# A change to a kernel

A Trainium2 kernel in raw Bass. Each change is traced through the code before it is run; then its result is given, and at the end why.

## The inputs

The reference program's inputs, by name, type and shape:

~~~text
x: float32 [4, 512, 512]
fside_BxSx1_0: float32 [4, 512, 1]
cond_2048: float32 [4, 512]
L1_cond_ada_w: float32 [512, 3072]
L1_cond_ada_b: float32 [3072]
L1_cond_qkv_w: float32 [512, 6144]
L1_cond_qkv_b: float32 [6144]
L1_cond_out_w: float32 [2048, 512]
L1_cond_out_b: float32 [512]
L1_cond_ffn_w1: float32 [512, 2048]
L1_cond_ffn_b1: float32 [2048]
L1_cond_ffn_w2: float32 [2048, 512]
L1_cond_ffn_b2: float32 [512]
~~~

## The kernel

This version passes the check below. Parts that the changes do not touch are left out, as marked.

~~~python
from contextlib import ExitStack
import numpy as np
import concourse.bass as bass
from concourse import mybir
F32 = mybir.dt.float32
F32R = mybir.dt.float32r
I32 = mybir.dt.int32
U16 = mybir.dt.uint16
BF16 = mybir.dt.bfloat16
F16 = mybir.dt.float16
ALU = mybir.AluOpType
ACT = mybir.ActivationFunctionType
AX = mybir.AxisListType
P = 128
B, T, D = 4, 512, 512
H, DH = 16, 128
F = 2048
KTOP = 5120
EPS = 1e-6
SCALE = DH ** -0.5
C = D // P
NT = T // P
KC = F // P
HALF = 1024
QUAD = 4
NHALF = 48
NQKV = 24
NUNIT = 12
STEPS = 32
LEVEL = 16
NCOUNT = T * T // P // 2
EXACT = "counts up to 2048 are exact in float16"
FIRST_TOTAL = 5
HEAD_STEPS = H - FIRST_TOTAL
ROWS = (slice(0, T // 2), slice(T // 2, T))
Y_PIECES = C + 1
LNS = 3
BANKS = {"out": (7, 4, 5, 6, 7), "mlp_out": (4, 5, 6, 7)}
TOP_BIT = float(1 << (LEVEL - 1))
COLS = {}
_at = 0
for _name, _n in (("bq", H), ("bk", H), ("bv", H), ("ob", C), ("b1", KC), ("b2", C),
                  ("ada_b", 6 * C), ("s", B * NT), ("cond", C * B)):
    COLS[_name] = (_at, _at + _n)
    _at += _n
NCOLS = _at
def bisection_slots():
    places = [("out", u, r) for u in range(1, 4) for r in range(4)][2:-4]
    places += [("mlp_in", u, r) for u in range(4) for r in range(4) if (u or r == 3) and (u < 3 or r)]
    places += [("mlp_out", u, r) for u in range(4) for r in range(4)]
    del places[LEVEL - HEAD_STEPS]
    return {place: HEAD_STEPS + n for n, place in enumerate(places[:STEPS - HEAD_STEPS])}
SLOTS = bisection_slots()
RANK_SLOT = ("mlp_out", 1, 1)
LN1_SLOT = ("mlp_out", 3, 1)
ADA_STEP = 8
def places():
    place = {}
    for q in range(QUAD):
        for j in range(2):
            place[v_half(q, j)] = (0, j)
    for h in range(H):
        place[qk_half(h)] = (1, h % 2)
    for unit in range(NUNIT):
        for j in range(2):
            place[unit_half(unit, j)] = (unit % 2, j)
    return place
def v_half(q, j):
    return j if q == 0 else 4 + 6 * (q - 1) + j
def qk_half(h):
    if h < 2:
        return 2 + h
    if h < 14:
        return 4 + 6 * ((h - 2) // 4) + 2 + (h - 2) % 4
    return 24 + h - 14
def unit_half(unit, j):
    return 22 + j if unit == 0 else NQKV + 2 * unit + j
PLACE = places()
PLACES = [(region, half) for region in range(2) for half in range(2)]
def turns():
    turn, uses = {}, dict.fromkeys(PLACES, 0)
    for n in range(NHALF):
        turn[n] = uses[PLACE[n]]
        uses[PLACE[n]] += 1
    return turn, uses
TURN, USES = turns()
def is_first(b):
    return isinstance(b, int) and b == 0
def block_kernel(nc, x, cond, weights, ada_w, cols, out):
    ctx = ExitStack()
    with ctx:
        here = [(nc.sbuf_base + 31) // 32 * 32]
        def at(name, shape, dt, offset):
            return nc.alloc_sbuf_tensor_at(name, shape, dt, offset=offset)
        def room(nbytes):
            offset = here[0]
            here[0] += (nbytes + 31) // 32 * 32
            assert here[0] <= nc.sbuf_usable_end, here[0]
            return offset
        def new(name, shape, dt):
            n = 4 if dt in (F32, F32R, I32) else 2
            for s in shape[1:]:
                n *= s
            return at(name, shape, dt, room(n))
        xm = new("xm", [P, NT, D], F32)
        adj = new("adj", [P, NT, D], F32)
# ... lines 107 to 113 left out
        act_at = room(2 * KC * T * 4)
        act = at("act", [P, 2, KC, T], F32R, act_at)
        adaw = at("adaw", [P, C, 6 * D], F32, act_at)
        prob_at = room(NT * T * 4)
        prob = at("prob", [P, NT, T], F32, prob_at)
        xr = at("xr", [P, NT, D], F32, prob_at)
        pt_at = room(2 * NT * T * 4)
        probT = at("probT", [P, 2, NT, T], F32R, pt_at)
        low = at("low", [P, NT * T], F32, pt_at)
        eqm = at("eqm", [P, NT * T], BF16, pt_at + NT * T * 4)
        gtm = at("gtm", [P, NT * T], BF16, pt_at + NT * T * 6)
        v_at = room(2 * 2 * NT * T * 4)
        v = at("v", [P, 2, 2, NT, QUAD * DH], F32R, v_at)
        yT = at("yT", [P, C, T], F32, v_at)
        z = at("z", [P, NT, D], F32, v_at + 8192)
        x2 = at("x2", [P, NT, D], F32, v_at + 16384)
        tmp = at("tmp", [P, 4, T], F32, v_at + 24576)
        tb = new("tb", [P, T], F32)
        flip = tb[:, :].bitcast(I32)
        passed_v = tb[:, :].bitcast(BF16)
        passed_s = new("passed_s", [P, NCOUNT], BF16)
        small = new("small", [P, NCOLS], F32)
        ident = new("ident", [P, P], F32)
        ones = new("ones", [P, P], F16)
        minus_half = new("minus_half", [P, P], F16)
        before = new("before", [P, P], F16)
        ada = new("ada", [P, 6 * C, B], F32)
        ada1 = new("ada1", [P, 2 * C], F32)
        ada2 = new("ada2", [P, 4 * C], F32)
        scur = new("scur", [P, NT], F32)
        rowmax = new("rowmax", [P, NT], F32)
        nbias = new("nbias", [P, NT], F32)
        nxmax = new("nxmax", [P, NT], F32)
        nxsum = new("nxsum", [P, NT], F32)
        rowsum = new("rowsum", [P, NT], F32)
        rinv = new("rinv", [P, NT], F32)
        stats = new("stats", [P, NT, 2, 6], F32)
        meanvar = new("meanvar", [P, NT, 2], F32)
        var = new("var", [P, NT], F32)
        std = new("std", [P, NT], F32)
        rstd = new("rstd", [P, NT], F32)
        newt = new("newt", [P, NT], F32)
        cand = new("cand", [P, 1], F32)
        step_up = new("step_up", [P, 1], F32)
        cnt_v = new("cnt_v", [P, 1], F16)
        cnt_s = new("cnt_s", [P, 1], F16)
        n_gt = new("n_gt", [P, 1], F16)
        n_eq = new("n_eq", [P, 1], F16)
        need = new("need", [P, 1], F32)
        table = new("table", [P, 1], F32)
        rank0 = new("rank0", [P, 1], F32)
        def col(name, i):
            return small[:, COLS[name][0] + i:COLS[name][0] + i + 1]
        scratch = nc.dram_tensor("split_weights", (NHALF, P, 2, HALF), F32, kind="Internal").ap()
        bank = [ctx.enter_context(nc.psum_tensor(f"bank{i}", [P, 512], F32)) for i in range(8)]
        def total(step):
            return bank[6 if step < HEAD_STEPS else 3]
        def sem(name):
            return ctx.enter_context(nc.semaphore(name))
        small_in, ada_in, xn_in, tb_in = sem("small_in"), sem("ada_in"), sem("xn_in"), sem("tb_in")
        xr_in = sem("xr_in")
        raw_in = [sem("raw_in0"), sem("raw_in1")]
        ident_zero, consts_ready = sem("ident_zero"), sem("consts_ready")
        w_hi, w_ready = sem("w_hi"), sem("w_ready")
        w_saved = {place: sem(f"w_saved{place[0]}{place[1]}") for place in PLACES}
# ... lines 179 to 194 left out
        cand_ready, counted_v, counted_s, total_ready = (sem("cand_ready"), sem("counted_v"),
                                                         sem("counted_s"), sem("total_ready"))
# ... lines 197 to 201 left out
        STORE_CREDIT = 16
# ... lines 203 to 206 left out
        def seq(view, b):
            return view[b] if isinstance(b, int) else view[bass.ds(b, 1)].rearrange("a p n -> (a p) n")
        def wait_apart(eng, signal, value):
            eng.wait_ge(signal, value)
            eng.sem_inc(waits_met, 1)
        def w_place(n):
            region, half = PLACE[n]
            return w[:, region, :, half * HALF:(half + 1) * HALF].bitcast(F32)
        def w_wait(eng, b, n):
            if is_first(b):
                eng.wait_ge(w_ready, n + 1)
            else:
                eng.wait_ge(w_in[PLACE[n]], b * (16 * USES[PLACE[n]]) + 16 * (TURN[n] + 1))
        @block.sync
        def _(sp):
            def save_split(n):
                sp.wait_ge(w_ready, n + 1)
                sp.dma_start(scratch[n], w_place(n)).then_inc(w_saved[PLACE[n]], 16)
            def load_raw(lo, hi):
                for n in range(lo, hi):
                    if n >= 2:
                        sp.wait_ge(w_ready, n - 1)
                    sp.dma_start(wraw[:, n % 2, :], weights[n]).then_inc(raw_in[n % 2], 16)
                    if n >= 2:
                        save_split(n - 2)
            def load_split(b, n, freed, count):
                wait_apart(sp, freed, count)
                sp.dma_start(w_place(n), scratch[n]).then_inc(w_in[PLACE[n]], 16)
            def load_v(b, q):
                for j in range(2):
                    if q:
                        load_split(b, v_half(q, j), v_done, b * H + QUAD * q)
                    else:
                        load_split(b, v_half(q, j), y2_done, b * C + (Y2_CREDIT - 1))
            def load_qk(b, h):
                if h >= 2:
                    load_split(b, qk_half(h), k_done, b * H + (h - 1))
                else:
                    load_split(b, qk_half(h), y2_done, b * C + Y2_CREDIT)
# ... lines 246 to 258 left out
            def load_x(b):
                sp.dma_start(rank, seq(x_seq, b)).then_inc(xn_in, 16)
                row = cond[b:b + 1, :] if isinstance(b, int) else cond[bass.ds(b, 1), :]
                sp.dma_start(tb[:, :], row.to_broadcast([P, T])).then_inc(tb_in, 16)
            def load_x_again(b):
                sp.dma_start(xr[:, :, :].rearrange("p i d -> p (i d)"), seq(x_seq, b)).then_inc(xr_in, 16)
            def store(b):
                wait_apart(sp, out_ready, b + 1)
                sp.dma_start(seq(out_seq, b), x2[:, :, :].rearrange("p i d -> p (i d)"))\
                    .then_inc(out_stored, 16)
            def first_sequence():
                load_raw(0, 4)
                wait_apart(sp, xm_ready, 1)
                load_x(1)
                load_raw(4, NQKV + 6)
                wait_apart(sp, pt_done, H * NT)
                load_x_again(1)
                load_raw(NQKV + 6, NHALF)
                save_split(NHALF - 2)
                save_split(NHALF - 1)
                for place in PLACES:
                    sp.wait_ge(w_saved[place], 16 * USES[place])
            def sequence(b, last=False):
                load_v(b, 0)
                load_qk(b, 0)
# ... lines 284 to 299 left out
                for u in range(3, NUNIT):
                    load_unit(b, u)
            sp.sem_inc(out_stored, STORE_CREDIT)
            for place in PLACES:
                sp.sem_inc(w_in[place], 16 * USES[place])
            sp.dma_start(small[:, :], cols).then_inc(small_in, 16)
            load_x(0)
            for c in range(C):
                sp.dma_start(adaw[:, c, :], ada_w[c * P:(c + 1) * P, :]).then_inc(ada_in, 16)
            load_x_again(0)
            first_sequence()
            with sp.Fori(1, B - 1) as b:
                sequence(b)
            sequence(B - 1, last=True)
            store(B - 1)
            sp.wait_ge(out_stored, 16 * B + STORE_CREDIT)
        @block.gpsimd
        def _(pool):
            minus_inf = pool.to_reg(float("-inf"))
            nc.gpsimd.memset(ident[:, :], 0.0).then_inc(ident_zero, 1)
            nc.gpsimd.memset(ones[:, :], 1.0).then_inc(ident_zero, 1)
            nc.gpsimd.memset(minus_half[:, :], -0.5).then_inc(consts_ready, 1)
            pool.wait_ge(ident_zero, 2)
            nc.gpsimd.affine_select(out=ident[:, :], in_=ident[:, :], compare_op=ALU.not_equal, fill=1.0,
                                    base=0, pattern=[[-1, P]], channel_multiplier=1).then_inc(consts_ready, 1)
            nc.gpsimd.affine_select(out=before[:, :], in_=ones[:, :], compare_op=ALU.is_gt, fill=0.0,
                                    base=0, pattern=[[1, P]], channel_multiplier=-1).then_inc(consts_ready, 1)
            def clear_diagonal(t):
                wait_apart(pool, adj_ready, t + 1)
                nc.gpsimd.affine_select(out=adj[:, :, :], in_=adj[:, :, :], compare_op=ALU.not_equal,
                                        fill=minus_inf, base=0, pattern=[[-1, NT], [1, T]],
                                        channel_multiplier=-NT).then_inc(diag_done, 1)
            def split_lo(n):
                region, half = PLACE[n]
                span = slice(half * HALF, (half + 1) * HALF)
                pool.wait_ge(w_hi, n + 1)
                nc.gpsimd.tensor_tensor(w[:, region, 1, span], wraw[:, n % 2, :],
                                        w[:, region, 0, span].bitcast(F32), ALU.subtract)\
                    .then_inc(w_ready, 1)
            def add_greater(t):
                pool.wait_ge(xr_in, t * 16 + 16)
                x_rows = xr[:, :, :].rearrange("p i d -> p (i d)")
                pool.wait_ge(ties_counted, t + 1)
                nc.gpsimd.tensor_tensor(x_rows, x_rows, gtm[:, :], ALU.add).then_inc(x_gt_ready, 1)
            def first_sequence():
                for n in range(NHALF):
                    if n == unit_half(NUNIT - 1, 0):
                        add_greater(1)
                    if n == qk_half(5):
                        clear_diagonal(1)
                    split_lo(n)
            clear_diagonal(0)
            add_greater(0)
            first_sequence()
            with pool.Fori(1, B - 1) as b:
                clear_diagonal(b + 1)
                add_greater(b + 1)
        @block.scalar
        def _(act_e):
            def topk_exp(t):
                for i in range(NT):
                    act_e.wait_ge(xmax_ready, t * NT + (i + 1))
                    ins = nc.scalar.activation(adj[:, i, :], adj[:, i, :], ACT.Exp, bias=nxmax[:, i:i + 1],
                                               accum_out=nxsum[:, i:i + 1])
                ins.then_inc(xexp_done, 1)
            def topk_count(t, step):
                src = keys16[:, NCOUNT:, 1] if step < LEVEL else low[:, NCOUNT:]
                act_e.wait_ge(cand_ready, t * STEPS + (step + 1))
                with nc.allow_low_precision(reason=EXACT):
                    nc.scalar.activation(passed_s[:, :], src, ACT.Sign, bias=cand[:, :], scale=-1.0,
                                         accum_out=cnt_s[:, :]).then_inc(counted_s, 1)
            def ln_root(k, lo=0, hi=NT):
                act_e.wait_ge(var_ready, k + 1)
                nc.scalar.activation(std[:, lo:hi], var[:, lo:hi], ACT.Sqrt).then_inc(std_ready, 1)
            def ln_hi(k, shift, scale1, rows=slice(0, T)):
                for c in range(C):
                    act_e.wait_ge(zt_done, k * C + (c + 1))
                    nc.scalar.activation(tmp[:, c, rows], bank[c][:, rows], ACT.Identity,
                                         bias=shift[:, c:c + 1], scale=scale1[:, c:c + 1]).then_inc(xt_full, 1)
                    nc.scalar.activation(xT[:, 0, c, rows], bank[c][:, rows], ACT.Identity,
                                         bias=shift[:, c:c + 1], scale=scale1[:, c:c + 1]).then_inc(xt_hi, 1)
            def split_hi(b, n, freed, count):
                if not is_first(b):
                    return
                region, half = PLACE[n]
                act_e.wait_ge(freed, count)
                if TURN[n]:
                    act_e.wait_ge(w_saved[PLACE[n]], 16 * TURN[n])
                act_e.wait_ge(raw_in[n % 2], 16 * (n // 2 + 1))
                nc.scalar.copy(w[:, region, 0, half * HALF:(half + 1) * HALF], wraw[:, n % 2, :])\
                    .then_inc(w_hi, 1)
            def split_v(b, q, *halves_of_it):
                for j in halves_of_it or (0, 1):
                    if q:
                        split_hi(b, v_half(q, j), v_done, b * H + QUAD * q)
                    else:
                        split_hi(b, v_half(q, j), y2_done, b * C + (Y2_CREDIT - 1))
            def split_qk(b, h):
                if h >= 2:
                    split_hi(b, qk_half(h), k_done, b * H + (h - 1))
                else:
                    split_hi(b, qk_half(h), y2_done, b * C + Y2_CREDIT)
# ... lines 402 to 414 left out
            def v_part(b, idx):
                act_e.wait_ge(v_done, b * H + (idx + 1))
                if idx == QUAD:
                    act_e.wait_ge(out_stored, b * 16 + STORE_CREDIT)
                bk = bank[4 + idx] if idx < 4 else bank[7]
                nc.scalar.copy(v[:, (idx // 4) % 2, 0, idx % 4, :], bk[:, :]).then_inc(v_hi, 1)
            def qk_part(b, h):
                act_e.wait_ge(q_done, b * H + (h + 1))
                nc.scalar.activation(qk[:, 0, 0, :], bank[4 if h else 1][:, :], ACT.Identity,
                                     bias=col("bq", h))\
                    .then_inc(q_hi, 1)
                act_e.wait_ge(k_done, b * H + (h + 1))
                nc.scalar.activation(qk[:, 1, 0, :], bank[5 if h else 2][:, :], ACT.Identity,
                                     bias=col("bk", h))\
                    .then_inc(k_hi, 1)
            def head(b, h, last):
                for i in range(NT):
                    if h == 0 and i == 1:
                        split_v(b, 1, 1)
                    act_e.wait_ge(nbias_ready, b * (H * NT) + (h * NT + i + 1))
                    nc.scalar.activation(prob[:, i, :], bank[i][:, :], ACT.Exp, bias=nbias[:, i:i + 1],
                                         scale=SCALE, accum_out=rowsum[:, i:i + 1]).then_inc(exp_done, 1)
# ... lines 437 to 442 left out
                for j in range(NT):
                    act_e.wait_ge(pt_done, b * (H * NT) + (h * NT + j + 1))
                    nc.scalar.copy(probT[:, 0, j, :], bank[j][:, :]).then_inc(pt_hi, 1)
                if FIRST_TOTAL <= h + 1 and not last:
# ... lines 447 to 451 left out
                refill(b, h, 0)
                act_e.wait_ge(pv_done, b * H + (h + 1))
                nc.scalar.activation(act[:, 0, h, :], bank[6][:, :], ACT.Identity, bias=col("bv", h))\
                    .then_inc(o_hi, 1)
                refill(b, h, 1)
            def refill(b, h, half):
                if h in (3, 7):
                    split_v(b, h // QUAD + 2, half)
                elif h == 11:
                    split_unit(b, 0, half)
            def sequence(b, last=False):
                split_qk(b, 0)
                split_qk(b, 1)
# ... lines 465 to 472 left out
                def next_count(place):
                    step = SLOTS.get(place)
                    if not last and step is not None and step + 1 < STEPS:
                        topk_count(b + 1, step + 1)
                split_unit(b, 2, 0)
# ... lines 478 to 491 left out
                for f in range(KC):
                    next_count(("mlp_in", f // 4, f % 4))
                    act_e.wait_ge(f_done, b * KC + (f + 1))
                    if f >= 4:
                        act_e.wait_ge(h_lo, b * KC + (f - 3))
                    nc.scalar.activation(tmp[:, f % 4, :], bank[4 + f % 4][:, :], ACT.Gelu,
                                         bias=col("b1", f)).then_inc(g_done, 1)
                    nc.scalar.activation(act[:, 0, f, :], bank[4 + f % 4][:, :], ACT.Gelu,
                                         bias=col("b1", f)).then_inc(h_hi, 1)
                    if f % 4 == 3:
                        split_unit(b, 6 + f // 4, 0)
                    elif f % 4 == 1 and f > 4:
                        split_unit(b, 5 + f // 4, 1)
                for u in range(4):
                    for r in range(4):
                        next_count(("mlp_out", u, r))
                        if r == 1 and u < 3:
                            split_unit(b, 9 + u, 1)
                        elif r == 3 and u < 2:
                            split_unit(b, 10 + u, 0)
                            if u == 1 and not last:
                                ln_root(b * LNS + LNS)
                        elif not last and (u, r) in ((2, 3), (3, 1)):
                            split_v(b + 1, 0, u - 2)
                if not last:
                    ln_hi(b * LNS + LNS, ada1[:, 0:C], ada1[:, C:2 * C])
            act_e.wait_ge(small_in, 16)
            act_e.wait_ge(consts_ready, 3)
            topk_exp(0)
            for step in range(STEPS):
                topk_count(0, step)
            split_v(0, 0)
            ln_root(0)
            ln_hi(0, ada1[:, 0:C], ada1[:, C:2 * C])
            sequence(0)
            with act_e.Fori(1, B - 1) as b:
                sequence(b)
            sequence(B - 1, last=True)
        @block.vector
        def _(dve):
            V = nc.vector
            def count(t, step):
                src = keys16[:, :NCOUNT, 1] if step < LEVEL else low[:, :NCOUNT]
                with nc.allow_low_precision(reason=EXACT):
                    V.tensor_scalar(passed_v, src, cand[:, :], None, op0=ALU.is_ge, op1=ALU.add,
                                    accum_out=cnt_v[:, :]).then_inc(counted_v, 1)
            def start_level(t, step):
                V.memset(cand[:, :], TOP_BIT - 0.5).then_inc(cand_ready, 1)
                dve.drain()
                count(t, step)
            def topk_rowmax(t):
                dve.wait_ge(xn_in, t * 16 + 16)
                for i in range(NT):
                    V.tensor_reduce(nxmax[:, i:i + 1], adj[:, i, :], AX.X, ALU.max, negate=True)\
                        .then_inc(xmax_ready, 1)
                if isinstance(t, int):
                    dve.wait_ge(small_in, 16)
                src = small[:, COLS["s"][0]:COLS["s"][1]].rearrange("p (b i) -> p b i", b=B)
                V.tensor_copy(scur[:, :], src[:, t, :] if isinstance(t, int) else
                              src[:, bass.ds(t, 1), :].rearrange("p a i -> p (a i)"))
            def topk_softmax(t):
                dve.wait_ge(xexp_done, t + 1)
                V.reciprocal(rinv[:, :], nxsum[:, :])
                dve.drain()
                for i in range(NT):
                    V.tensor_scalar(adj[:, i, :], adj[:, i, :], rinv[:, i:i + 1], float(np.float32(T ** -0.5)),
                                    ALU.mult, ALU.mult)
            def topk_adj(t):
                dve.drain()
                dve.wait_ge(tb_in, t * 16 + 16)
                for i in range(NT):
                    ins = V.scalar_tensor_tensor(adj[:, i, :], tb[:, :], scur[:, i:i + 1], adj[:, i, :],
                                                 ALU.mult, ALU.mult)
                ins.then_inc(adj_ready, 1)
            def topk_keys(t, lo, hi):
                if lo == 0:
                    dve.wait_ge(diag_done, t + 1)
                for i in range(lo, hi):
                    part = keys[:, i * T:(i + 1) * T]
                    V.tensor_scalar(flip, part, 31, -(1 << 31), ALU.arith_shift_right, ALU.bitwise_or)
                    dve.drain()
                    V.tensor_tensor(part, part, flip, ALU.bitwise_xor)
                    dve.drain()
            def topk_step(t, step):
                topk_move(t, step)
                if step % LEVEL != LEVEL - 1:
                    count(t, step + 1)
            def topk_move(t, step):
                dve.wait_ge(total_ready, t * STEPS + (step + 1))
                bit = TOP_BIT / (1 << step % LEVEL)
                V.tensor_scalar(step_up[:, :], total(step)[:, 0:1], float(KTOP - P * NCOUNT // 2) - 0.5, bit,
                                ALU.is_gt, ALU.mult)
                dve.drain()
                move = V.scalar_tensor_tensor(cand[:, :], step_up[:, :], -bit / 2, cand[:, :], ALU.add, ALU.add)
                if step % LEVEL != LEVEL - 1:
                    move.then_inc(cand_ready, 1)
                dve.drain()
                if step == LEVEL - 1:
                    V.tensor_scalar(low[:, :], keys16[:, :, 1], cand[:, :], float(1 << 17),
                                    ALU.subtract, ALU.mult)
                    dve.drain()
                    V.tensor_tensor(low[:, :], low[:, :], keys16[:, :, 0], ALU.add)
                    dve.drain()
                    start_level(t, step + 1)
                elif step == STEPS - 1:
                    with nc.allow_low_precision(reason=EXACT):
                        V.tensor_scalar(eqm[:, :], low[:, :], cand[:, :], None, op0=ALU.is_equal, op1=ALU.add,
                                        accum_out=n_eq[:, :])
                        V.tensor_scalar(gtm[:, :], low[:, :], cand[:, :], None, op0=ALU.is_gt, op1=ALU.add,
                                        accum_out=n_gt[:, :]).then_inc(ties_counted, 1)
            def topk_mask(t):
                dve.wait_ge(ranks_ready, t + 1)
                V.tensor_scalar(need[:, :], bank[3][:, 0:1], -1.0, float(KTOP), ALU.mult, ALU.add)
                V.tensor_copy(rank0[:, :], bank[3][:, 1:2])
                dve.drain()
                V.tensor_tensor_scan(rank, eqm[:, :], eqm[:, :], rank0[:, :], ALU.add, ALU.max)
                dve.drain()
                V.scalar_tensor_tensor(eqm[:, :], rank, need[:, :], eqm[:, :], ALU.is_le, ALU.mult)
                dve.drain()
                dve.wait_ge(x_gt_ready, t + 1)
                V.tensor_tensor(xm[:, :, :].rearrange("p i d -> p (i d)"),
                                xr[:, :, :].rearrange("p i d -> p (i d)"), eqm[:, :], ALU.add)\
                    .then_inc(xm_ready, 1)
                dve.drain()
            def row_stats(src, part, lo, hi, tiles=range(NT)):
                for i in tiles:
                    V.bn_stats(stats[:, i, part, :], src[:, i, lo:hi])
            def normalise(k, src, parts, lo=0, hi=NT):
                dve.drain()
                for i in range(lo, hi):
                    V.bn_aggr(meanvar[:, i, :], stats[:, i, 0:parts, :].rearrange("p a s -> p (a s)"))
                dve.drain()
                V.tensor_scalar(var[:, lo:hi], meanvar[:, lo:hi, 1], EPS, None, ALU.add).then_inc(var_ready, 1)
                dve.wait_ge(std_ready, k + 1)
                V.reciprocal(rstd[:, lo:hi], std[:, lo:hi])
                dve.drain()
                V.tensor_tensor(newt[:, lo:hi], rstd[:, lo:hi], rstd[:, lo:hi], ALU.mult)
                dve.drain()
                V.scalar_tensor_tensor(newt[:, lo:hi], newt[:, lo:hi], -0.5, var[:, lo:hi], ALU.mult, ALU.mult)
                dve.drain()
                V.scalar_tensor_tensor(rstd[:, lo:hi], newt[:, lo:hi], 1.5, rstd[:, lo:hi], ALU.add, ALU.mult)
                dve.drain()
                for i in range(lo, hi):
                    V.tensor_scalar(z[:, i, :], src[:, i, :], meanvar[:, i, 0:1], rstd[:, i:i + 1],
                                    ALU.subtract, ALU.mult).then_inc(z_ready, 1)
            def modulate_lo(k, rows=slice(0, T)):
                for c in range(C):
                    dve.wait_ge(xt_full, k * C + (c + 1))
                    dve.wait_ge(xt_hi, k * C + (c + 1))
                    V.tensor_tensor(xT[:, 1, c, rows], tmp[:, c, rows], xT[:, 0, c, rows].bitcast(F32),
                                    ALU.subtract).then_inc(xt_lo, 1)
            def v_part(b, idx):
                dve.wait_ge(v_hi, b * H + (idx + 1))
                bk = bank[4 + idx] if idx < 4 else bank[7]
                V.tensor_tensor(v[:, (idx // 4) % 2, 1, idx % 4, :], bk[:, :],
                                v[:, (idx // 4) % 2, 0, idx % 4, :].bitcast(F32), ALU.subtract).then_inc(v_lo, 1)
            def biased_lo(dst, src, bias, hi):
                return V.scalar_tensor_tensor(dst, src, bias, hi.bitcast(F32), ALU.add, ALU.subtract)
            def qk_part(b, h):
                dve.wait_ge(q_hi, b * H + (h + 1))
                biased_lo(qk[:, 0, 1, :], bank[4 if h else 1][:, :], col("bq", h), qk[:, 0, 0, :]).then_inc(q_lo, 1)
                dve.wait_ge(k_hi, b * H + (h + 1))
                biased_lo(qk[:, 1, 1, :], bank[5 if h else 2][:, :], col("bk", h), qk[:, 1, 0, :]).then_inc(k_lo, 1)
# ... lines 655 to 668 left out
            def head(b, h, last):
                tile = h * NT
                for i in range(NT + 1):
# ... lines 672 to 674 left out
                    if i:
                        dve.wait_ge(exp_done, b * (H * NT) + (tile + i))
                        V.reciprocal(rinv[:, i - 1:i], rowsum[:, i - 1:i])
                    dve.drain()
                    if i < NT:
                        V.tensor_scalar(nbias[:, i:i + 1], rowmax[:, i:i + 1], -SCALE, None, ALU.mult)\
# ... lines 681 to 698 left out
            def gate(gated, u, bias, gates, bk, rows=slice(0, T)):
                V.tensor_scalar(yT[:, u, rows], bk[:, rows], col(bias, u), gates[:, u:u + 1],
                                ALU.add, ALU.mult).then_inc(gated, 1)
            def hidden_lo(b, f):
                dve.wait_ge(h_hi, b * KC + (f + 1))
                V.tensor_tensor(act[:, 1, f, :], tmp[:, f % 4, :], act[:, 0, f, :].bitcast(F32),
                                ALU.subtract).then_inc(h_lo, 1)
            def sequence(b, last=False):
                src = ada[:, 2 * C:6 * C, b] if isinstance(b, int) else \
                    ada[:, 2 * C:6 * C, bass.ds(b, 1)].rearrange("p c a -> p (c a)")
# ... lines 709 to 715 left out
                def step_at(place):
                    if not last and place in SLOTS:
                        topk_step(b + 1, SLOTS[place])
                def attn_gate(u, half=0):
                    dve.wait_ge(y_done, b * Y_PIECES + (u + 1 + half))
                    gate(y_gated, u, "ob", ada2[:, 0:C], bank[BANKS["out"][u + half]],
                         ROWS[half] if u == C - 1 else slice(0, T))
                def mlp_gate(u):
                    dve.wait_ge(y2_done, b * C + (u + 1 + Y2_CREDIT))
                    gate(y2_gated, u, "b2", ada2[:, 3 * C:4 * C], bank[BANKS["mlp_out"][u]])
                def add_back(u, base, lo=0, hi=NT):
                    part = slice(u * P, (u + 1) * P)
                    return V.tensor_tensor(x2[:, lo:hi, part], base[:, lo:hi, part],
                                           bank[u][:, lo * P:hi * P].rearrange("p (i j) -> p i j", i=hi - lo),
                                           ALU.add)
                def attn_add(u, half=0):
                    dve.wait_ge(y_back, b * Y_PIECES + (u + 1 + half))
                    if u < C - 1:
                        return add_back(u, xm)
                    return add_back(u, xm, half * NT // 2, (half + 1) * NT // 2)
                def mlp_add(u):
                    dve.wait_ge(y2_back, b * C + (u + 1))
                    return add_back(u, x2)
# ... lines 739 to 749 left out
                attn_add(3, 0)
                dve.drain()
                row_stats(x2, 0, 0, D, range(0, NT // 2))
                normalise(b * LNS + 1, x2, 1, 0, NT // 2)
                attn_gate(3, 1)
                attn_add(3, 1).then_inc(y_added, 1)
                dve.drain()
                row_stats(x2, 0, 0, D, range(NT // 2, NT))
                modulate_lo(b * LNS + 1, ROWS[0])
                normalise(b * LNS + 2, x2, 1, NT // 2, NT)
                modulate_lo(b * LNS + 2, ROWS[1])
                V.tensor_tensor(x2[:, :, :].rearrange("p i d -> p (i d)"),
                                x2[:, :, :].rearrange("p i d -> p (i d)"),
                                xm[:, :, :].rearrange("p i d -> p (i d)"), ALU.add)
                for f in range(KC):
                    step_at(("mlp_in", f // 4, f % 4))
# ... lines 766 to 774 left out
                            mlp_add(0)
                        if u == 3 and r == 0:
                            mlp_add(1)
                            mlp_add(2).then_inc(y2_added, 1)
                        if not last and ("mlp_out", u, r) == RANK_SLOT:
                            topk_mask(b + 1)
                            next_modulation(b + 1)
                            row_stats(xm, 0, 0, D)
                            normalise(b * LNS + LNS, xm, 1)
                if not last:
                    modulate_lo(b * LNS + LNS)
                mlp_gate(3)
                mlp_add(3).then_inc(out_ready, 1)
            def next_modulation(t):
                src = ada[:, 0:2 * C, t] if isinstance(t, int) else \
                    ada[:, 0:2 * C, bass.ds(t, 1)].rearrange("p c a -> p (c a)")
                V.tensor_copy(ada1[:, :], src)
            topk_rowmax(0)
            topk_softmax(0)
            topk_adj(0)
            topk_keys(0, 0, NT)
            start_level(0, 0)
            for step in range(STEPS):
                topk_step(0, step)
            dve.wait_ge(ada_done, 1)
            ada_b = small[:, COLS["ada_b"][0]:COLS["ada_b"][1]]
            V.tensor_tensor(ada[:, :, :], bank[0][:, 0:6 * C * B].rearrange("p (m b) -> p m b", b=B),
                            ada_b.unsqueeze(2).to_broadcast([P, 6 * C, B]), ALU.add)
            dve.drain()
            for part in (1, 4):
                V.tensor_scalar(ada[:, part * C:(part + 1) * C, :], ada[:, part * C:(part + 1) * C, :],
                                1.0, None, ALU.add)
            dve.drain()
            next_modulation(0)
            topk_mask(0)
            row_stats(xm, 0, 0, D)
            normalise(0, xm, 1)
            modulate_lo(0)
            V.memset(newt[:, :], 0.0).then_inc(o_lo, 1)
            sequence(0)
            with dve.Fori(1, B - 1) as b:
                sequence(b)
            sequence(B - 1, last=True)
        @block.tensor
        def _(pe):
            def mm3(dst, w_hi_ap, w_lo_ap, x_hi_ap, x_lo_ap, first, last):
                pe.matmul(dst, w_hi_ap, x_hi_ap, start=first, stop=False)
                pe.matmul(dst, w_hi_ap, x_lo_ap, start=False, stop=False)
                return pe.matmul(dst, w_lo_ap, x_hi_ap, start=False, stop=last)
            def take_total(t, step):
                pe.wait_ge(counted_v, t * STEPS + (step + 1))
                pe.wait_ge(counted_s, t * STEPS + (step + 1))
                pe.matmul(total(step)[:, 0:1], ones[:, :], cnt_v[:, :], start=True, stop=False)
                pe.matmul(total(step)[:, 0:1], minus_half[:, :], cnt_s[:, :], start=False, stop=True)\
                    .then_inc(total_ready, 1)
            def take_ranks(t):
                pe.wait_ge(ties_counted, t + 1)
                pe.matmul(bank[3][:, 0:1], ones[:, :], n_gt[:, :], start=True, stop=True)
                pe.matmul(bank[3][:, 1:2], before[:, :], n_eq[:, :], start=True, stop=True)\
                    .then_inc(ranks_ready, 1)
            def transpose_z(k, tiles=range(NT), chunks=range(C)):
                for i in tiles:
                    pe.wait_ge(z_ready, k * NT + (i + 1))
                    for c in chunks:
                        ins = pe.transpose(bank[c][:, i * P:(i + 1) * P], z[:, i, c * P:(c + 1) * P], ident[:, :])
                        if i == tiles[-1]:
                            ins.then_inc(zt_done, 1)
            def v_mm(bk, m, c):
                part, rows = slice(c * T, (c + 1) * T), slice(m * P, (m + 1) * P)
                return mm3(bk[:, :], xT[:, 0, c, rows], xT[:, 1, c, rows], w[:, 0, 0, part], w[:, 0, 1, part],
                           c == 0, c == C - 1)
            def first_v_tiles(b):
                for c in range(C):
                    if c % 2 == 0:
                        w_wait(pe, b, v_half(0, c // 2))
                    pe.wait_ge(xt_lo, b * (LNS * C) + (c + 1))
                    for m in range(NT - 1):
                        ins = v_mm(bank[4 + m], m, c)
                        if c == C - 1:
                            ins.then_inc(v_done, 1)
            def v_tile(b, idx):
                q, m = idx // 4, idx % 4
                if idx >= QUAD:
                    pe.wait_ge(v_lo, b * H + idx)
                for c in range(C):
                    if m == 0 and c % 2 == 0:
                        w_wait(pe, b, v_half(q, c // 2))
                    ins = v_mm(bank[7], m, c)
                ins.then_inc(v_done, 1)
            def qk_proj(b, h):
                w_wait(pe, b, qk_half(h))
                for which, done in ((0, q_done), (1, k_done)):
                    bk = bank[(4 if h else 1) + which]
                    if h == 1:
                        pe.wait_ge(v_lo, b * H + (which + 1))
                    for c in range(C):
                        part = slice((h % 2) * HALF + c * 2 * P + which * P, (h % 2) * HALF + c * 2 * P + which * P + P)
                        ins = mm3(bk[:, :], w[:, 1, 0, part], w[:, 1, 1, part], xT[:, 0, c, :], xT[:, 1, c, :],
                                  c == 0, c == C - 1)
                    ins.then_inc(done, 1)
            def head(b, h, last):
                pe.wait_ge(q_lo, b * H + (h + 1))
                pe.wait_ge(k_lo, b * H + (h + 1))
                for i in range(NT):
                    rows = slice(i * P, (i + 1) * P)
                    mm3(bank[i][:, :], qk[:, 0, 0, rows], qk[:, 0, 1, rows], qk[:, 1, 0, :], qk[:, 1, 1, :],
                        True, True).then_inc(scores, 1)
                step = h - FIRST_TOTAL
                if 0 <= step < HEAD_STEPS and not last:
# ... lines 884 to 891 left out
                for j in range(NT):
                    for i in range(NT):
                        ins = pe.transpose(bank[j][:, i * P:(i + 1) * P], prob[:, i, j * P:(j + 1) * P], ident[:, :])
                    ins.then_inc(pt_done, 1)
                if h + QUAD < H:
                    v_tile(b, h + QUAD)
# ... lines 898 to 907 left out
                for j in range(NT):
                    pe.wait_ge(pt_lo, b * (H * NT) + (h * NT + j + 1))
                    part = slice(m * P, (m + 1) * P)
                    ins = mm3(bank[6][:, :], v[:, q % 2, 0, j, part], v[:, q % 2, 1, j, part],
                              probT[:, 0, j, :], probT[:, 1, j, :], j == 0, j == NT - 1)
                ins.then_inc(pv_done, 1)
            def transpose_back(b, u, gated, back, tiles=range(NT), half=0):
                per = Y_PIECES if gated is y_gated else C
                pe.wait_ge(gated, b * per + (u + 1 + half))
                for i in tiles:
                    ins = pe.transpose(bank[u][:, i * P:(i + 1) * P], yT[:, u, i * P:(i + 1) * P], ident[:, :])
                ins.then_inc(back, 1)
            def wide(b, phase, u, lo, hi, done, rows=slice(0, T), half=0):
                unit = (0 if phase == "out" else 8) + u
                for kc in range(lo, hi):
# ... lines 923 to 930 left out
                    part = slice(kc * P, (kc + 1) * P)
                    ins = mm3(bank[BANKS[phase][u + half]][:, rows], w[:, unit % 2, 0, part], w[:, unit % 2, 1, part],
                              act[:, 0, kc, rows], act[:, 1, kc, rows], kc == 0, kc == KC - 1)
                    if kc == KC - 1:
                        ins.then_inc(done, 1)
            def between(b, place, last):
                if last:
                    return
                if place in SLOTS:
                    take_total(b + 1, SLOTS[place])
                if place == RANK_SLOT:
                    take_ranks(b + 1)
                if place == LN1_SLOT:
                    pe.wait_ge(y2_added, b + 1)
                    transpose_z(b * 2 + 2)
            def mlp_in(b, last):
                def mm(f, c, rows=slice(0, T)):
                    unit = 4 + f // 4
                    part = slice(c * T + (f % 4) * P, c * T + (f % 4 + 1) * P)
                    return mm3(bank[4 + f % 4][:, rows], w[:, unit % 2, 0, part], w[:, unit % 2, 1, part],
                               xT[:, 0, c, rows], xT[:, 1, c, rows], c == 0, c == C - 1)
                for half in range(2):
                    if half:
                        transpose_z(b * 2 + 1, range(NT // 2, NT))
                    for c in range(C):
# ... lines 956 to 958 left out
                        for f in range(4):
                            ins = mm(f, c, ROWS[half])
                            if half and c == C - 1:
                                ins.then_inc(f_done, 1)
                between(b, ("mlp_in", 0, 3), last)
                for f in range(4, KC):
                    pe.wait_ge(h_hi, b * KC + (f - 3))
                    for c in range(C):
                        if f % 4 == 0 and c % 2 == 0:
                            w_wait(pe, b, unit_half(4 + f // 4, c // 2))
                        ins = mm(f, c)
                    ins.then_inc(f_done, 1)
                    between(b, ("mlp_in", f // 4, f % 4), last)
            def sequence(b, last=False):
                first_v_tiles(b)
                qk_proj(b, 0)
# ... lines 975 to 989 left out
                wide(b, "out", 3, 0, 2, y_done, ROWS[1], 1)
                transpose_back(b, 3, y_gated, y_back, range(0, NT // 2))
                wide(b, "out", 3, 2, KC, y_done, ROWS[1], 1)
                transpose_z(b * 2 + 1, range(0, NT // 2), range(0, C - 1))
                transpose_back(b, 3, y_gated, y_back, range(NT // 2, NT), 1)
                pe.wait_ge(y_added, b + 1)
                transpose_z(b * 2 + 1, range(0, NT // 2), range(C - 1, C))
                mlp_in(b, last)
                for u in range(4):
                    for r in range(4):
                        wide(b, "mlp_out", u, 4 * r, 4 * r + 4, y2_done)
                        if (u, r) == (1, 2):
                            transpose_back(b, 0, y2_gated, y2_back)
                        elif (u, r) == (3, 0):
                            transpose_back(b, 1, y2_gated, y2_back)
                            transpose_back(b, 2, y2_gated, y2_back)
                        between(b, ("mlp_out", u, r), last)
                if not last:
                    pe.wait_ge(xt_lo, b * (LNS * C) + (LNS + 1) * C)
                transpose_back(b, 3, y2_gated, y2_back)
            pe.sem_inc(y2_done, Y2_CREDIT)
            pe.wait_ge(consts_ready, 3)
            c0 = COLS["cond"][0]
            for step in range(STEPS):
                take_total(0, step)
                if step == ADA_STEP:
                    pe.wait_ge(small_in, 16)
                    pe.wait_ge(ada_in, 16 * C)
                if step >= ADA_STEP:
                    m = step - ADA_STEP
                    for c in range(C):
                        ins = pe.matmul(bank[0][:, m * B:(m + 1) * B], adaw[:, c, m * P:(m + 1) * P],
                                        small[:, c0 + c * B:c0 + (c + 1) * B], start=c == 0, stop=c == C - 1)
            ins.then_inc(ada_done, 1)
            take_ranks(0)
            transpose_z(0)
            sequence(0)
            with pe.Fori(1, B - 1) as b:
                sequence(b)
            sequence(B - 1, last=True)
def _half_units(qkv_w, out_w, w1, w2):
    n = H * DH
    q = qkv_w.reshape(C, P, 3 * n)
    def pack(a):
        return a.transpose(1, 0, 2).reshape(P, -1)
# ... lines 1035 to 1049 left out
def kernel(x, fside_BxSx1_0, cond_2048, L1_cond_ada_w, L1_cond_ada_b, L1_cond_qkv_w, L1_cond_qkv_b,
# ... lines 1051 to 1057 left out
    def columns(a):
        return a.reshape(-1, P).T
# ... lines 1060 to 1063 left out
    arrays = {"x_in": np.ascontiguousarray(x), "cond_in": np.ascontiguousarray(cond),
              "weights_in": _half_units(qkv_w, out_w, w1, w2), "ada_w_in": np.ascontiguousarray(ada_w),
              "cols_in": np.ascontiguousarray(cols)}
    nc = bacc.Bacc("TRN2", target_bir_lowering=False, num_devices=1)
    args = [nc.dram_tensor(name, a.shape, mybir.dt.from_np(a.dtype), kind="ExternalInput").ap()
            for name, a in arrays.items()]
    out = nc.dram_tensor("out", (B, T, D), F32, kind="ExternalOutput").ap()
# ... lines 1071 to 1073 left out
~~~

## The check

Each version is built for the chip and then run in the instruction-level simulator with its race detector on. The run must end, and the outputs must be finite and agree with the reference within bounds. A version can fail by a data race, a semaphore race, a deadlock, NaN or inf, wrong values, a read of memory that it has not written, or a refusal by the build. The simulator fills memory that was never written with NaN and refuses most reads of bytes that still belong to an earlier tile.

## Change 1, to the kernel above

~~~diff
--- before.py
+++ after.py
@@ -37,6 +37,9 @@
 LNS = 3
 BANKS = {"out": (7, 4, 5, 6, 7), "mlp_out": (4, 5, 6, 7)}
 TOP_BIT = float(1 << (LEVEL - 1))
+BIG = float(1 << (LEVEL + 1))
+SHORT = P * NCOUNT // 2 - KTOP + 0.5
+CONSTS = 6
 COLS = {}
 _at = 0
 for _name, _n in (("bq", H), ("bk", H), ("bv", H), ("ob", C), ("b1", KC), ("b2", C),
@@ -135,7 +138,6 @@
         small = new("small", [P, NCOLS], F32)
         ident = new("ident", [P, P], F32)
         ones = new("ones", [P, P], F16)
-        minus_half = new("minus_half", [P, P], F16)
         before = new("before", [P, P], F16)
         ada = new("ada", [P, 6 * C, B], F32)
         ada1 = new("ada1", [P, 2 * C], F32)
@@ -154,7 +156,11 @@
         rstd = new("rstd", [P, NT], F32)
         newt = new("newt", [P, NT], F32)
         cand = new("cand", [P, 1], F32)
-        step_up = new("step_up", [P, 1], F32)
+        span = new("span", [P, 2], F32)
+        reach = new("reach", [P, 2 * LEVEL], F32)
+        big = new("big", [P, P], BF16)
+        minus_half_big = new("minus_half_big", [P, P], BF16)
+        offset = new("offset", [P, 1], F16)
         cnt_v = new("cnt_v", [P, 1], F16)
         cnt_s = new("cnt_s", [P, 1], F16)
         n_gt = new("n_gt", [P, 1], F16)
@@ -318,7 +324,16 @@
             minus_inf = pool.to_reg(float("-inf"))
             nc.gpsimd.memset(ident[:, :], 0.0).then_inc(ident_zero, 1)
             nc.gpsimd.memset(ones[:, :], 1.0).then_inc(ident_zero, 1)
-            nc.gpsimd.memset(minus_half[:, :], -0.5).then_inc(consts_ready, 1)
+            nc.gpsimd.memset(big[:, :], BIG).then_inc(consts_ready, 1)
+            nc.gpsimd.memset(minus_half_big[:, :], -BIG / 2).then_inc(consts_ready, 1)
+            nc.gpsimd.memset(offset[:, :], float(SHORT // P))
+            pool.drain()
+            nc.gpsimd.memset(offset[0:1, :], SHORT - SHORT // P * (P - 1)).then_inc(consts_ready, 1)
+            for step in range(LEVEL):
+                far = TOP_BIT / (1 << step) / 2
+                nc.gpsimd.memset(reach[:, 2 * step:2 * step + 1], -far)
+                ins = nc.gpsimd.memset(reach[:, 2 * step + 1:2 * step + 2], far)
+            ins.then_inc(consts_ready, 1)
             pool.wait_ge(ident_zero, 2)
             nc.gpsimd.affine_select(out=ident[:, :], in_=ident[:, :], compare_op=ALU.not_equal, fill=1.0,
                                     base=0, pattern=[[-1, P]], channel_multiplier=1).then_inc(consts_ready, 1)
@@ -516,7 +531,7 @@
                 if not last:
                     ln_hi(b * LNS + LNS, ada1[:, 0:C], ada1[:, C:2 * C])
             act_e.wait_ge(small_in, 16)
-            act_e.wait_ge(consts_ready, 3)
+            act_e.wait_ge(consts_ready, CONSTS)
             topk_exp(0)
             for step in range(STEPS):
                 topk_count(0, step)
@@ -535,6 +550,9 @@
                 with nc.allow_low_precision(reason=EXACT):
                     V.tensor_scalar(passed_v, src, cand[:, :], None, op0=ALU.is_ge, op1=ALU.add,
                                     accum_out=cnt_v[:, :]).then_inc(counted_v, 1)
+                at = 2 * (step % LEVEL)
+                V.tensor_scalar(span[:, :], reach[:, at:at + 2], cand[:, :], None, ALU.add)
+                dve.drain()
             def start_level(t, step):
                 V.memset(cand[:, :], TOP_BIT - 0.5).then_inc(cand_ready, 1)
                 dve.drain()
@@ -578,11 +596,8 @@
                     count(t, step + 1)
             def topk_move(t, step):
                 dve.wait_ge(total_ready, t * STEPS + (step + 1))
-                bit = TOP_BIT / (1 << step % LEVEL)
-                V.tensor_scalar(step_up[:, :], total(step)[:, 0:1], float(KTOP - P * NCOUNT // 2) - 0.5, bit,
-                                ALU.is_gt, ALU.mult)
-                dve.drain()
-                move = V.scalar_tensor_tensor(cand[:, :], step_up[:, :], -bit / 2, cand[:, :], ALU.add, ALU.add)
+                move = V.tensor_scalar(cand[:, :], total(step)[:, 0:1], span[:, 0:1], span[:, 1:2],
+                                       ALU.max, ALU.min)
                 if step % LEVEL != LEVEL - 1:
                     move.then_inc(cand_ready, 1)
                 dve.drain()
@@ -793,6 +808,7 @@
             topk_softmax(0)
             topk_adj(0)
             topk_keys(0, 0, NT)
+            dve.wait_ge(consts_ready, CONSTS)
             start_level(0, 0)
             for step in range(STEPS):
                 topk_step(0, step)
@@ -822,10 +838,11 @@
                 pe.matmul(dst, w_hi_ap, x_lo_ap, start=False, stop=False)
                 return pe.matmul(dst, w_lo_ap, x_hi_ap, start=False, stop=last)
             def take_total(t, step):
+                pe.matmul(total(step)[:, 0:1], big[:, :], offset[:, :], start=True, stop=False)
                 pe.wait_ge(counted_v, t * STEPS + (step + 1))
                 pe.wait_ge(counted_s, t * STEPS + (step + 1))
-                pe.matmul(total(step)[:, 0:1], ones[:, :], cnt_v[:, :], start=True, stop=False)
-                pe.matmul(total(step)[:, 0:1], minus_half[:, :], cnt_s[:, :], start=False, stop=True)\
+                pe.matmul(total(step)[:, 0:1], big[:, :], cnt_v[:, :], start=False, stop=False)
+                pe.matmul(total(step)[:, 0:1], minus_half_big[:, :], cnt_s[:, :], start=False, stop=True)\
                     .then_inc(total_ready, 1)
             def take_ranks(t):
                 pe.wait_ge(ties_counted, t + 1)
@@ -1008,7 +1025,7 @@
                     pe.wait_ge(xt_lo, b * (LNS * C) + (LNS + 1) * C)
                 transpose_back(b, 3, y2_gated, y2_back)
             pe.sem_inc(y2_done, Y2_CREDIT)
-            pe.wait_ge(consts_ready, 3)
+            pe.wait_ge(consts_ready, CONSTS)
             c0 = COLS["cond"][0]
             for step in range(STEPS):
                 take_total(0, step)
~~~

### Trace

1. The diff, hunk by hunk.
   - Constants BIG, SHORT and CONSTS are added.
   - `minus_half` goes. `step_up` is replaced by `span` [P,2] and `reach` [P,32] in F32, `big` and `minus_half_big` [P,P] in BF16, and `offset` [P,1] in F16.
   - Pool: new memsets, with more increments of `consts_ready`.
   - ACT: the wait on `consts_ready` becomes CONSTS.
   - DVE `count`: a `tensor_scalar` into `span` and a drain are added.
   - DVE `topk_move`: two instructions become one max/min clamp that reads `total(step)[:, 0:1]` and `span`.
   - DVE start: a wait on `consts_ready`.
   - PE `take_total`: a third matmul, big x offset, is placed before both waits with start=True. The other two use start=False.
   - PE start: the wait becomes CONSTS.

2. Constants. BIG = 2^17 and TOP_BIT = 32768. NCOUNT = 512*512/128/2 = 1024, so SHORT = 65536 - 5120 + 0.5 = 60416.5. `SHORT // P` is 472, and partition 0 gets 60416.5 - 472*127 = 472.5. float16 has a step of 0.25 there, so both are exact. The column sum over 128 partitions is 472*127 + 472.5 = 60416.5. 2^17 and -2^16 are powers of two, exact in bfloat16.

3. Does the clamp compute the old move? The old test was V - S/2 > -60416.5, with a move of +bit/2 if true and -bit/2 otherwise. The new total is 2^17 * (V - S/2 + 60416.5). With cand at a half-integer no sign is zero, so S is even and the bracket is an integer plus 0.5. Its magnitude is at least 0.5 and the product at least 65536. `span` holds cand - far and cand + far with far = bit/2, both below 65536 in magnitude. Max then min therefore selects the upper end for a positive total and the lower end for a negative one. Partial sums need about 18 significant bits, within fp32. The arithmetic agrees with the old code.

4. `consts_ready` count. The increments are big 1, minus_half_big 2, offset on partition 0 3, last reach 4, ident select 5, before select 6. That equals CONSTS, and `ones` is covered by `ident_zero` 2 before the selects. The two offset memsets overlap on partition 0, with `pool.drain()` between them. The `reach` memsets write disjoint columns, each core taking its own partitions in order, and only the last one increments. Completion of that last one means every core has passed the earlier ones.

5. `span` on DVE. Step 0: `start_level` sets cand, drains, and count(0,0) writes span from reach[0:2]. topk_move(0,0) reads it after the drain at the end of `count`. Step 7: count(t,7) reads reach[14:16], and the move for 7 uses it. Step 15: count(t,15) read reach[30:32]; the move then leads to start_level(t,16), where 16 % 16 = 0 gives reach[0:2] again. Each span write comes after the previous move's drain. The indices are in range. The clamp has one PSUM tensor input and two [P,1] scalars of the same dtype F32, which the Trainium skill allows.

6. cand between engines. The move for a step waits `total_ready`, which comes after both counts, so ACT has finished reading cand. DVE's own span read is drained. That edge is unchanged.

7. Operand kinds on PE: a BF16 stationary with an F16 moving operand. Both are 2-byte; the Trainium skill does not say whether the mixture is refused. This stays a small risk of a build refusal.

8. Now `take_total`. The old order was wait counted_v, wait counted_s, then the start=True write. The new order is:
   `pe.matmul(total(step)[:, 0:1], big[:, :], offset[:, :], start=True, stop=False)`
   `pe.wait_ge(counted_v, t * STEPS + (step + 1))`
   Question: what holds the first write behind DVE's read of the previous total? `total(step)` returns bank 6 for steps 0 to 10 and bank 3 for 11 to 31, so neighbouring steps share one column.

9. First trips, t = 0. PE passes `consts_ready` 6 and writes bank 6 column 0 for step 0, which nobody has read. It waits for counted_v 1 and counted_s 1, issues two matmuls, and total_ready becomes 1. The loop goes to step 1 directly, as step < ADA_STEP = 8 adds nothing between. The next PE instruction is the start=True write of bank 6 column 0, with no wait.
   DVE, on total_ready 1, starts `V.tensor_scalar(cand[:, :], total(step)[:, 0:1], span[:, 0:1], span[:, 1:2], ...)`, which reads bank 6 column 0. Its only later signals to PE are cand_ready through ACT to counted_s 2, and counted_v 2 from count(0,1). PE waits for both only after the write. Nothing orders the write and the read, and they lie in the same bank and quadrants.

10. Middle trip, step 9. After take_total(0,8), PE runs 4 matmuls for m = 0 on bank 0, once small_in and ada_in are met. These delay it by time but wait on nothing from DVE's move for step 8. The write for step 9 again has no edge to that read. At step 11 the bank changes to 3, so that one write is clear of step 10's read. Step 12 meets the read of step 11 in bank 3. Step 31 has the same relation to step 30.

11. Could another wait stand in? `wait_ge(counted_v, step)` from the previous call proves only that the count for the previous step ended, which precedes the move that reads the total. The accumulation order on PE itself holds, as matmuls complete in program order. The missing edge is DVE to PE only. Besides the race, an early overwrite would give the clamp the value 2^17 * 60416.5, hence always the upper end. That would be a wrong-value consequence of the same fault.

12. Later sequences, briefly. `between` calls take_total(b+1, step) after other matmul groups, and its early write to bank 3 lacks the counted waits too. The head variant around bank 6, where ACT reads `bank[6]` for o_hi, lies in partly omitted lines (884 to 891, 898 to 907), so no claim is made there.

13. Weighing. The constants, the clamp, the span and the semaphore counts hold. The offset matmul, hoisted over the waits, is unordered with the DVE read of the preceding total on every schedule from step 1 of the first sequence. That comes before any output could be compared. The mixed dtypes are only a possible refusal. The forecast is a data race on bank 6 column 0.

Verdict before the run: it fails with a data race (chance of passing: 4 in 100).

### Result

The version failed with a data race.

~~~text
PsumBankConflict: PSUM bank conflict (core 0): DVE READ(bank6) and the earlier PE WRITE(bank6) both use PSUM bank 6, partitions 0-31, and nothing orders them: the earlier instruction is PE instruction #4 and engine DVE is only synchronized with PE instructions through #3.
Prior Instruction I-6810 :  PE Matmult out=[dt.float32@bank6_set:[[512, 128], [1, 1]]] in=[dt.float16@offset_95_set:[[1, 128], [1, 1]], dt.bfloat16@big_93_set:[[128, 128], [1, 128]]] start_tensor_calc=True stop_tensor_calc=False tile_size=(128, 128) tile_position=(0, 0) 
Current Instruction I-3090 : DVE TensorScalarPtr wait:S[total_ready]>=1 out=[dt.float32@cand_90_set:[[1, 128], [1, 1]]] in=[dt.float32@bank6_set:[[512, 128], [1, 1]], dt.float32@span_91_set:[[2, 128], [1, 1]], dt.float32@span_91_set+1:[[2, 128], [1, 1]]] op0=AluOpType.max reverse0=False op1=AluOpType.min reverse1=False apply_transpose=False is_tensor_scalar_addr=False is_scalar_tensor_tensor=False is_tensor_tensor_scan=False negate_second_output=False  update:S[cand_ready]++1
~~~

## Trying a fix

Step 9 of the trace found this fault: the message's PE Matmult with `offset` and `big` is step 1's hoisted write to `bank6`, and the DVE TensorScalarPtr waiting for `total_ready` 1 is step 0's clamp. Both counted waits must precede the write, in the shared `take_total`.

~~~diff
--- before.py
+++ after.py
@@ -839,7 +839,7 @@
                 return pe.matmul(dst, w_lo_ap, x_hi_ap, start=False, stop=last)
             def take_total(t, step):
-                pe.matmul(total(step)[:, 0:1], big[:, :], offset[:, :], start=True, stop=False)
                 pe.wait_ge(counted_v, t * STEPS + (step + 1))
                 pe.wait_ge(counted_s, t * STEPS + (step + 1))
+                pe.matmul(total(step)[:, 0:1], big[:, :], offset[:, :], start=True, stop=False)
                 pe.matmul(total(step)[:, 0:1], big[:, :], cnt_v[:, :], start=False, stop=False)
                 pe.matmul(total(step)[:, 0:1], minus_half_big[:, :], cnt_s[:, :], start=False, stop=True)\
~~~

`counted_v` for a step comes from a count issued after the preceding clamp and its drain, so the start=True write now follows that read. Both waits precede every write, as in the passing kernel, which also covers later uses of banks 3 and 6. The three matmuls, the scaled total and the clamp stay, and no count or space changes. The remaining risk is a value or ordering fault in `span` or the constants that the first message hid, which looks small. Chance of passing: 93 in 100.

The patched version passed the check.

The run confirms that the patched order passes the simulator's check; it was not run on a chip. The patch cures the fault, restoring the original edge, and gives up only the offset matmul's head start. "Both counted waits must precede the write" is too strong for this read: `counted_v` alone orders it, since `count` follows the clamp and its drain. A matmul between the waits was not tested.

## Why change 1 failed

The rule is that two engines on one PSUM bank and quadrant need an order; the Trainium skill's PSUM page says that the hardware does not arbitrate but raises `PSUM_COLLISION`, and colliding reads mostly get wrong data. Before the change, `counted_v` ahead of the `start=True` matmul gave that order. Even without overlap, an early write makes the clamp take the upper end. A chip would be harmed too (not run).

The trace in hindsight. The forecast was right. Step 9 decided it, and step 11 ruled out the earlier counted waits as cover; both hold.

The message prints the float16 moving and bfloat16 stationary operands in a built program, which settles the doubt of step 7. The pass of the patched version supports steps 2 to 6, in the simulator only. Step 12 left the head's use of bank 6 open, as it rests partly on left-out lines.

To carry over. When a PSUM accumulation gains an opening matmul hoisted above semaphore waits, check whether those waits also ordered it after another engine's access to that bank and quadrant, such as a read of the previous total, even though the new matmul's own operands need no wait.
